# A change to a kernel

A Trainium2 kernel in raw Bass. Each change is traced through the code before it is run; then its result is given, and at the end why.

## The kernel

This version passes the check below. Parts that the changes do not touch are left out, as marked.

~~~python
from contextlib import ExitStack
from concourse import mybir
F32 = mybir.dt.float32
F16 = mybir.dt.float16
I32 = mybir.dt.int32
U32 = mybir.dt.uint32
ALU = mybir.AluOpType
ACT = mybir.ActivationFunctionType
X = mybir.AxisListType.X
P = 128
T = 2048
D = 512
KD = D // P
HID = 1376
KH = -(-HID // P)
# ... lines 16 to 18 left out
CH = 256
# ... lines 20 to 25 left out
TAPS = 4
NE = 8
ER = NE * LORA
RA = NE + ER
# ... lines 30 to 67 left out
def build(nc, A, out):
    with ExitStack() as ctx:
        def sb(name, shape, dt=F32, c=ctx):
            return c.enter_context(nc.sbuf_tensor(name, shape, dt))
        def ps(name, shape, c):
            return c.enter_context(nc.psum_tensor(name, shape, F32))
        def sems(names, c=ctx):
            return {n: c.enter_context(nc.semaphore(n)) for n in names.split()}
        x2_dram = nc.dram_tensor("x2_scratch", (T, D), F32, kind="Internal").ap()
        bt_dram = nc.dram_tensor("bt_scratch", (NCH, 1, (NS + KC) * CH), F32, kind="Internal").ap()
        wi_h = sb("wi_h", [P, KD, 2 * DI], F16)
        wi_l = sb("wi_l", [P, KD, 2 * DI], F16)
        wo = sb("wo", [P, KI, D])
        ba_h = sb("ba_h", [P, KD, D], F16)
        ba_l = sb("ba_l", [P, KD, D], F16)
        lb = sb("lb", [P, D])
        wx = sb("wx", [P, KI, RDT + 2 * NS])
        ra_h = sb("ra_h", [P, KD, RA], F16)
        ra_l = sb("ra_l", [P, KD, RA], F16)
# ... lines 87 to 93 stand in the diff
        h_l = sb("h_l", [P, KD, CH], F16)
        x2 = sb("x2", [P, TT, D])
        taps = sb("taps", [P, KI, TAPS + 1])
# ... lines 97 to 109 stand in the diff
            g_h = sb("g_h", [P, KD, HID], F16, layer0)
            g_l = sb("g_l", [P, KD, HID], F16, layer0)
            u_h = sb("u_h", [P, KD, HID], F16, layer0)
            u_l = sb("u_l", [P, KD, HID], F16, layer0)
            d_h = sb("d_h", [P, KH, D], F16, layer0)
            d_l = sb("d_l", [P, KH, D], F16, layer0)
            mod0 = sb("mod0", [P, 2, D], F32, layer0)
            scale0 = sb("scale0", [P, 2, KD], F32, layer0)
            shift0 = sb("shift0", [P, 2, KD], F32, layer0)
            ga_bias = sb("ga_bias", [P, D], F32, layer0)
            W0 = {"w0_h": w0_h, "w0_l": w0_l, "g_h": g_h, "g_l": g_l, "u_h": u_h, "u_l": u_l, "d_h": d_h, "d_l": d_l,
                  "mod0": mod0, "scale0": scale0, "shift0": shift0, "ga_bias": ga_bias}
            W0.update(W)
            with ExitStack() as c:
                layer_0(nc, A, x2_dram, W0, c, sb, ps, sems)
        with ExitStack() as c:
            layer_1(nc, A, x2_dram, bt_dram, out, W, c, sb, ps, sems)
def products(pe, out, left, right, first=True, last=True):
    n = len(left)
    for k, ((lh, ll), (rh, rl)) in enumerate(zip(left, right)):
        pe.matmul(out, lh, rh, start=(first and k == 0), stop=False)
        pe.matmul(out, lh, rl, start=False, stop=False)
        mm = pe.matmul(out, ll, rh, start=False, stop=(last and k == n - 1))
    return mm
def layer_0(nc, A, x2_dram, W, c, sb, ps, sems):
# ... lines 135 to 137 left out
    x1r = W["x2"]
    scaled = sb("scaled", [P, D], F32, c)
    h1_h, h1_l = W["h_h"], W["h_l"]
    h2_h = sb("h2_h", [P, KD, CH], F16, c)
    h2_l = sb("h2_l", [P, KD, CH], F16, c)
    hid_h = sb("hid_h", [P, KH, CH], F16, c)
    hid_l = sb("hid_l", [P, KH, CH], F16, c)
    RING = 3
    sil = sb("sil", [P, RING, CH], F32, c)
    hT = sb("hT", [P, TT, KD, P], F32, c)
    hid = sb("hid", [P, RING, CH], F32, c)
    stats = sb("stats", [P, TT, 6], F32, c)
    mv = sb("mv", [P, TT, 2], F32, c)
    veps = sb("veps", [P, TT], F32, c)
    rstd = sb("rstd", [P, TT], F32, c)
    wm = sb("wm", [P, KD, D], F32, c)
    stage = sb("stage1", [P, 2048], F32, c)
    bsum = sb("bsum", [P, 2 * DI], F32, c)
    msum = sb("msum1", [P, 2, D], F32, c)
# ... lines 157 to 163 stand in the diff
    early = [flat(W[n]).bitcast(F32)[:, j * 2048:(j + 1) * 2048] for n in ("wi_h", "wi_l") for j in range(2)]
    early += [flat(hid_h).bitcast(F32), flat(hid_l).bitcast(F32)]
    wmod = [W["wo"][:, j * KD:(j + 1) * KD] for j in range(2)] + [wm[:]]
    b_f, b_s = bsum[0:6 * LORA, 0:HID], flat(W["ba_h"])[0:6 * LORA, 0:HID]
    a_f, a_s = stage[0:6 * LORA, 0:2 * D], W["lb"][0:6 * LORA, :].bitcast(F16)
    d_f = flat(wm)[0:LK, 0:HID + D]
    da_s, db_s = flat(W["ba_l"])[0:LK, 0:HID], flat(W["ba_h"])[0:LK, HID:HID + D]
    silu_cb = stage[:, 2 * D:3 * D].rearrange("p (k q) -> p k q", k=KD)
    mask_sum, mask_on, blk32 = gate1[:, 0:KD * NB], gate1[:, KD * NB:2 * KD * NB], gate1[:, P:2 * P]
    picked = scaled[:].rearrange("p (m q) -> p m q", q=P)
    ps_t = ps("ps_t", [P, TT, KD, P], c)
    ps_gu = ps("ps_gu", [P, 4, 2, CH], c)
    ps_o = ps("ps_o", [P, TT, D], c)
    S = sems("x_loaded xb_done stats_done aggr_done veps_done rstd_done norm_done hT_done t_mm t_hi t_lo "
             "lin_mm o_used x1_done x1r_done gu_mm sil_done hid_done hid_hi hid_lo down_mm x2_done "
             "wm_loaded wm_used st_loaded st_pre st_hi st_used prep_step prep_sum prep_mm prep_read "
# ... lines 180 to 189 left out
    mod_at = (mod_bank, ps_o[:, 1], turn_bank[1], mod_bank, mod_bank, turn_bank[0])
# ... lines 191 to 203 left out
    def pair(q):
        tiles = (2 * q, 2 * q + 1) if q < DPAIRS - 1 else (2 * q,)
        piece = (0, 0, 1, 1, 2, 3)[q]
        rows = hid_rows(tiles[0])
        at = (tiles[0] - down_tiles[piece][0]) * D
        slot = SLOT[NP + piece]
        return tiles, piece, rows, slice(at, at + len(tiles) * D), early[slot][0:rows, at:at + len(tiles) * D]
    def pair_part(t, q):
        tiles, _, rows, _, _ = pair(q)
        return t[0:rows, tiles[0]:tiles[-1] + 1].rearrange("p k n -> p (k n)")
# ... lines 214 to 218 left out
    ga, gb = W["mod0"][:, 0, :], W["mod0"][:, 1, :]
# ... lines 220 to 226 left out
    def _(sp):
# ... lines 228 to 244 left out
        def down_piece(j):
# ... lines 246 to 248 left out
            rows = hid_rows(a)
            src = A["down_w"][a * P:a * P + (b - a - 1) * P + rows, :]
# ... lines 251 to 253 left out
            else:
                sp.dma_start(early[SLOT[n]][0:rows, 0:D], src).then_inc(stage_in[SLOT[n]], 16)
        sp.dma_start(cvec[:], A["c"]).then_inc(S["cvec_loaded"], 16)
        sp.dma_start(xa[:], x_v[0]).then_inc(S["x_loaded"], 16)
        sp.dma_start(W["ident"][:], A["ident"]).then_inc(W["const_loaded"], 16)
        sp.dma_start(blk32, A["blk32"]).then_inc(W["const_loaded"], 16)
# ... lines 260 to 268 left out
        sp.dma_start(W["ga_bias"][:], A["bias"].to_broadcast([P, D])).then_inc(S["bias_loaded"], 16)
# ... lines 270 to 293 left out
        def prep(k):
# ... lines 295 to 310 left out
            if k == 5:
                staged(7, A["router_A"], KD * RA)
                staged(8, A["lora_B"], D)
            if k == 6:
                sp.wait_ge(S["st_used"], 9)
                sp.dma_start(stage[32:34, 0:DI], A["conv_row"].to_broadcast([2, DI])).then_inc(S["st_loaded"], 16)
        def chunk(k):
            sp.wait_ge(S["t_mm"], value(k, 4, 3))
            if k == LASTK:
                sp.wait_ge(W["x2_stored"], 16)
# ... lines 321 to 323 left out
        def store(k):
            sp.wait_ge(S["x2_done"], value(k, TT, 1))
            sp.dma_start(x2_v[k], x1r[:]).then_inc(W["x2_stored"], 16)
# ... lines 327 to 336 left out
        sp.dma_start(W["wx"][:], A["W_x"]).then_inc(W["wx_loaded"], 16)
        sp.dma_start(W["taps"][:], A["conv"]).then_inc(W["wx_loaded"], 16)
        sp.dma_start(W["d_vec"][:], A["D"]).then_inc(W["wx_loaded"], 16)
        sp.dma_start(W["expert"][:], A["expert"]).then_inc(W["wx_loaded"], 16)
# ... lines 341 to 346 left out
        sp.wait_ge(W["wx_loaded"], 16 * 4)
    @block.tensor
    def _(pe):
        pe.wait_ge(W["const_loaded"], 32)
# ... lines 351 to 361 left out
        def modulation(i):
# ... lines 363 to 370 left out
            if MODS[i] in (2, 5):
                for k in range(KD):
                    mm = pe.matmul(mod_at[i], silu_cb[:, k, :], w[:, k], start=(k == 0), stop=(k == KD - 1))
            else:
                for q in range(KD):
                    for k in range(KD):
                        mm = pe.matmul(mod_at[i][:, q:q + 1], w[:, k, q * P:(q + 1) * P], W["silu_c"][:, 0, k:k + 1],
                                       start=(k == 0), stop=(k == KD - 1))
            mm.then_inc(S["wmod_used"], 1)
        def lora(n):
# ... lines 381 to 389 left out
            for a in range(0, HID, D):
                b = min(HID, a + D)
                mm = pe.matmul(ps_lora[:, a:b], a_s[:, at:at + P], b_s[:, a:b], start=True, stop=True)
            mm.then_inc(S["lora_mm"], 1)
        def down_lora(q):
            tiles, _, rows, _, _ = pair(q)
# ... lines 396 to 401 left out
            for j, k in enumerate(tiles):
                mm = pe.matmul(ps_o[0:rows, j], da_s[:, k * P:k * P + rows], db_s, start=True, stop=True)
            mm.then_inc(S["lora_mm"], 1)
        def linear(n, first):
            for t in range(TT):
# ... lines 407 to 410 left out
                products(pe, ps_o[:, t], [(h1_h[:, k, tok], h1_l[:, k, tok]) for k in range(KD)],
                         [(W["w0_h"][:, k], W["w0_l"][:, k]) for k in range(KD)]).then_inc(S["lin_mm"], 1)
        def gate_up(k, m):
            rows = hid_rows(m)
            cols = slice(m * P, m * P + rows)
            if m == 0:
                pe.wait_ge(S["t_lo"], k * (2 * TT) + (TT + 2 * TT))
            pe.wait_ge(S["hid_done"], k * KH + (m + 1))
            dst = ps_gu[0:rows, m % 4]
            right = [(h2_h[:, i], h2_l[:, i]) for i in range(KD)]
            products(pe, dst[:, 0], [(W["g_h"][:, i, cols], W["g_l"][:, i, cols]) for i in range(KD)], right)
            products(pe, dst[:, 1], [(W["u_h"][:, i, cols], W["u_l"][:, i, cols]) for i in range(KD)], right)\
                .then_inc(S["gu_mm"], 1)
        def prep(k):
            srcs = {0: (msum[:, 0], msum[:, 1]), 1: (msum[:, 0],), 2: (msum[:, 0],), 3: (bsum[:, 0:D], bsum[:, D:2 * D]),
# ... lines 426 to 436 stand in the diff
            pe.wait_ge(S["o_used"], k * (2 * TT) + ((1 if last else 3) + t))
            tok = slice(t * P, (t + 1) * P)
            left = [(hid_h[0:hid_rows(m), m, tok], hid_l[0:hid_rows(m), m, tok]) for m in range(KH)]
            right = [(W["d_h"][0:hid_rows(m), m], W["d_l"][0:hid_rows(m), m]) for m in range(KH)]
            products(pe, ps_o[:, t], left[:early], right[:early], True, False)
            for m in range(early, KH):
                pe.wait_ge(S["hid_lo"], k * KH + (m + 1 + HID_LAG))
                mm = products(pe, ps_o[:, t], left[m:m + 1], right[m:m + 1], False, m == KH - 1)
            mm.then_inc(S["down_mm"], 1)
        pe.wait_ge(S["act_begun"], 1)
        modulation(0)
        turn(0)
        lora(G0)
        modulation(1)
        pe.wait_ge(S["dve_begun"], 2)
        pe.matmul(ps_o[:, 0, 0:KD * NB], blk32, mask_sum, start=True, stop=True).then_inc(S["mask_mm"], 1)
# ... lines 453 to 487 left out
    def _(act):
# ... lines 489 to 504 left out
        def silu(k, m):
            rows = hid_rows(m)
            act.wait_ge(S["gu_mm"], value(k, KH, m))
            act.wait_ge(S["hid_done"], k * KH + (m + GU_LAG - HID_LAG + 1))
            nc.scalar.activation(sil[0:rows, m % RING], ps_gu[0:rows, m % 4, 0], ACT.Silu, scale=1.0 / WS)\
              .then_inc(S["sil_done"], 1)
        def hidden_high(k, m):
            rows = hid_rows(m)
# ... lines 513 to 515 left out
            nc.scalar.activation(hid_h[0:rows, m], hid[0:rows, m % RING], ACT.Copy).then_inc(S["hid_hi"], 1)
# ... lines 517 to 525 left out
        def router_high():
            act.wait_ge(S["st_loaded"], 16 * 8)
            for j in range(KD):
                op = nc.scalar.activation(W["ra_h"][:, j], stage[:, j * RA:(j + 1) * RA], ACT.Identity, scale=scale1[:, 1, j:j + 1])
# ... lines 530 to 557 left out
        nc.scalar.activation(W["silu_c"][:], cvec[:], ACT.Silu).then_inc(S["act_begun"], 1)
# ... lines 559 to 566 left out
            high_part(n)
        act.wait_ge(S["mod_done"], 5)
        high(1, 1, h2_h)
        for n in range(U0, NP):
            high_part(n)
        act.wait_ge(S["d_loaded"], 16)
        nc.scalar.activation(da_s, d_f[:, 0:HID], ACT.Copy, scale=LS).then_inc(S["lora_hi"], 1)
        nc.scalar.activation(db_s, d_f[:, HID:], ACT.Copy, scale=LS).then_inc(S["lora_hi"], 1)
        for k in range(LASTK):
            gate_ups(k, False)
            high(k * 2 + 3, 1, h2_h)
        gate_ups(LASTK, True)
    @block.gpsimd
    def _(pool):
# ... lines 581 to 587 stand in the diff
        def low_part(n):
            pool.wait_ge(S["stage_hi"], n)
            _, _, cols, _, hi, lo = pieces[n]
            nc.gpsimd.tensor_tensor(lo, early[SLOT[n]][:, 0:cols], hi, ALU.subtract).then_inc(S["stage_lo_p"], 1)
        def down_low(q):
            pool.wait_ge(S["stage_hi"], NP + q)
            nc.gpsimd.tensor_tensor(pair_part(W["d_l"], q), pair(q)[4], pair_part(W["d_h"], q), ALU.subtract).then_inc(S["stage_lo_p"], 1)
        def add_bias(n):
            pool.wait_ge(S["x_loaded"], n * 16 + 16)
            pool.wait_ge(S["x1_done"], n * TT)
            nc.gpsimd.tensor_tensor(xb[:], xa[:], W["ga_bias"][:].unsqueeze(1).to_broadcast([P, TT, D]), ALU.add)\
              .then_inc(S["xb_done"], 1)
        def inv_std(e):
            pool.wait_ge(S["aggr_done"], e * TT + TT)
            nc.gpsimd.tensor_tensor(veps[:], mv[:, :, 1], W["epsilon"][:], ALU.add).then_inc(S["veps_done"], 1)
            pool.wait_ge(S["veps_done"], e + 1)
            nc.gpsimd.tensor_tensor(rstd[:], veps[:], W["mhalf"][:, 0:TT], ALU.pow).then_inc(S["rstd_done"], 1)
        def hidden_low(k, m):
            rows = hid_rows(m)
            pool.wait_ge(S["hid_hi"], value(k, KH, m))
            nc.gpsimd.tensor_tensor(hid_l[0:rows, m], hid[0:rows, m % RING], hid_h[0:rows, m], ALU.subtract)\
              .then_inc(S["hid_lo"], 1)
        def keep_x1(n, first):
            pool.wait_ge(S["x1_done"], n * TT + TT)
            if not first:
                pool.wait_ge(W["x2_stored"], n * 16)
            pool.sem_inc(W["met_pool"], 1)
# ... lines 615 to 636 left out
    def _(dve):
# ... lines 638 to 640 left out
        def statistics(e, src):
            for t in range(TT):
                nc.vector.bn_stats(stats[:, t], src[:, t]).then_inc(S["stats_done"], 1)
            for t in range(TT):
                dve.wait_ge(S["stats_done"], e * TT + (t + 1))
                dve.sem_inc(W["met_dve"], 1)
# ... lines 647 to 657 left out
        def hidden(k, m):
            rows = hid_rows(m)
            dve.wait_ge(S["sil_done"], value(k, KH, m))
            dve.wait_ge(S["hid_lo"], k * KH + (m + 1))
            nc.vector.scalar_tensor_tensor(hid[0:rows, m % RING], ps_gu[0:rows, m % 4, 1], 1.0 / WS,
                                           sil[0:rows, m % RING], ALU.mult, ALU.mult).then_inc(S["hid_done"], 1)
        def add_linear(n, first):
            for t in range(TT):
                dve.wait_ge(S["lin_mm"], n * TT + (t + 1))
                nc.vector.tensor_tensor(scaled[:], ps_o[:, t], ga, ALU.mult).then_inc(S["o_used"], 1)
# ... lines 668 to 675 left out
        def add_swiglu(k, t, last):
            dve.wait_ge(S["down_mm"], k * TT + (t + 1 + TT))
            nc.vector.tensor_tensor(scaled[:], ps_o[:, t], gb, ALU.mult).then_inc(S["o_used"], 1)
# ... lines 679 to 681 left out
            nc.vector.scalar_tensor_tensor(x1r[:, t], scaled[:], 1.0, x1r[:, t], ALU.mult, ALU.add,
                                           accum_out=W["x2_sum"][:, at:at + 1]).then_inc(S["x2_done"], 1)
# ... lines 684 to 695 left out
        def mod_sum(no, slot):
            dve.wait_ge(S["wm_loaded"], 16 * (no + 1))
            stepped(weighted_sum(msum[:, slot], [wm[:, k] for k in range(KD)], [W["silu_c"][:, 1, k:k + 1] for k in range(KD)]))
            dve.sem_inc(S["wm_used"], 1)
            dve.sem_inc(S["prep_sum"], 1)
        def diagonal(dst, src):
            stepped(nc.vector.tensor_tensor(picked, src, W["ident"][:].unsqueeze(1).to_broadcast([P, KD, P]), ALU.mult))
            stepped(nc.vector.tensor_reduce(dst, picked, X, ALU.add))
        def adaln(m, t):
            reads[0] += 1
            dve.wait_ge(S["prep_mm"], reads[0])
# ... lines 707 to 731 left out
        def wout(a):
            dve.wait_ge(S["st_loaded"], 16 * (5 + a))
            stepped(nc.vector.tensor_tensor(W["wo"][:, 4 * a:4 * a + 4], stage[:].rearrange("p (k n) -> p k n", n=D),
                                            gate1[:].unsqueeze(1).to_broadcast([P, 4, D]), ALU.mult))
            dve.sem_inc(S["st_used"], 1)
        def in_bias():
            for t in range(TT):
                reads[0] += 1
                dve.wait_ge(S["prep_mm"], reads[0])
                diagonal(W["b_in"][:, t * KD:(t + 1) * KD], ps_t[:, t])
                dve.sem_inc(S["prep_read"], 1)
        def split_row(dst, src, high, scale=WS):
# ... lines 744 to 746 left out
        def gate_bias():
            reads[0] += 2
            dve.wait_ge(S["prep_mm"], reads[0])
            split_row(W["gb"], ps_t[0:2].rearrange("p t k q -> p (t k q)"), scaled[0:2].bitcast(F16))
            dve.sem_inc(S["prep_read"], 2)
        def base_times():
            dve.wait_ge(S["st_loaded"], 16 * 7)
            v = stage[:].rearrange("p (k n) -> p k n", n=D)
            nc.vector.tensor_tensor(v, v, gate1[:].unsqueeze(1).to_broadcast([P, KD, D]), ALU.mult).then_inc(S["st_pre"], 1)
        def split_low(no, high, low, w):
            dve.wait_ge(S["st_hi"], no)
            for k in range(KD):
                op = nc.vector.scalar_tensor_tensor(low[:, k], stage[:, k * w:(k + 1) * w], scale1[:, 1, k:k + 1], high[:, k],
                                                    ALU.mult, ALU.subtract)
            stepped(op)
        def row_sum(dst, w):
            stepped(weighted_sum(dst, [stage[:, k * w:(k + 1) * w] for k in range(KD)], [shift1[:, 1, k:k + 1] for k in range(KD)]))
            dve.sem_inc(S["st_used"], 1)
            dve.sem_inc(S["prep_sum"], 1)
# ... lines 766 to 771 stand in the diff
            if k == 0:
                if m == 3:
                    mod_sum(0, 0)
                if m == 6:
                    mod_sum(1, 1)
                if m == 10:
                    adaln(0, 0)
                    adaln(1, 1)
            if k in (1, 2):
                if m == 2:
                    mod_sum(k + 1, 0)
                if m in (3, 9):
                    win_low(2 * (k - 1) + (m == 9))
                if m in (5, 10):
# ... lines 786 to 801 left out
            if k == 5:
                if m == 2:
                    base_times()
                if m == 5:
                    split_low(KD + 1, W["ba_h"], W["ba_l"], D)
                if m == 6:
                    row_sum(msum[:, 0], D)
                if m == 9:
                    split_low(KD + 2, W["ra_h"], W["ra_l"], RA)
                if m == 10:
                    row_sum(msum[:, 1, 0:RA], RA)
                    row_bias(W["bb"], 64, D)
            if k == 6:
                if m == 3:
                    dve.wait_ge(S["st_loaded"], 16 * 9)
# ... lines 817 to 823 stand in the diff
            if k == 7 and m == 6:
                dve.wait_ge(W["wx_loaded"], 16 * 4)
                stepped(nc.vector.tensor_scalar(W["taps"][:], W["taps"][:], 0.5, None, ALU.mult))
            if k == 7 and m == 10:
                gate_bias()
        def adaln_0(i):
            m = MODS[i]
            dve.wait_ge(S["wmod_used"], i + 1)
            src = mod_at[i]
            if m in (2, 5):
                dst = W["mod0"][:, m // 3, :]
                stepped(nc.vector.tensor_scalar(scaled[:], src, 0.0, 2.0, ALU.is_ge, ALU.mult))
                stepped(nc.vector.tensor_copy(dst, src))
                stepped(nc.vector.scalar_tensor_tensor(dst, dst, -1.0, dst, ALU.mult, ALU.max))
# ... lines 838 to 845 left out
            nc.vector.scalar_tensor_tensor(low, src, LS, low, ALU.mult, ALU.subtract).then_inc(S["lora_split"], 1)
        def add_lora(n):
            dve.wait_ge(stage_in[SLOT[n]], slot_use(n))
            dve.wait_ge(S["lora_mm"], n if n == G0 else n - 1)
            st = early[SLOT[n]][:, 0:HID]
            nc.vector.scalar_tensor_tensor(st, st, WS, ps_lora[:, 0:HID], ALU.mult, ALU.add).then_inc(S["stage_pre"], 1)
        def low_part(n):
            dve.wait_ge(S["stage_hi"], n)
            _, _, cols, _, hi, lo = pieces[n]
            nc.vector.tensor_tensor(lo, early[SLOT[n]][:, 0:cols], hi, ALU.subtract).then_inc(S["stage_lo"], 1)
        def add_down_lora(q):
            tiles, piece, rows, _, st = pair(q)
            n = NP + piece
            dve.wait_ge(stage_in[SLOT[n]], slot_use(n))
# ... lines 860 to 865 stand in the diff
        statistics(0, xa)
        dve.wait_ge(S["act_begun"], 2)
        normalise(0, xa)
        lora_low(1, a_s[4 * LORA:6 * LORA, :], a_f[4 * LORA:6 * LORA, :])
        lora_low(2, b_s[2 * LORA:4 * LORA, :], b_f[2 * LORA:4 * LORA, :])
        adaln_0(0)
        dve.wait_ge(stage_in[0], 16)
        nc.vector.tensor_reduce(mask_sum, early[0].bitcast(I32).rearrange("p (b w) -> p b w", w=32), X, ALU.add).then_inc(S["dve_begun"], 1)
        adaln_0(1)
        dve.wait_ge(S["mask_mm"], 1)
        nc.vector.tensor_scalar(mask_on, ps_o[:, 0, 0:KD * NB], 0.0, None, ALU.is_gt).then_inc(S["dve_begun"], 1)
        dve.wait_ge(S["dve_begun"], 3)
        dve.sem_inc(S["stage_lo"], 1)
# ... lines 879 to 881 left out
        nc.vector.scalar_tensor_tensor(blocks, blocks, WS, mask_on.unsqueeze(2).to_broadcast([P, KD * NB, 32]), ALU.mult, ALU.mult)\
# ... lines 883 to 890 left out
        nc.vector.scalar_tensor_tensor(W["ga_bias"][:], W["mod0"][:, 0, :], WS, W["ga_bias"][:], ALU.mult, ALU.mult).then_inc(W["bias_done"], 1)
        dve.wait_ge(W["bias_done"], 1)
        nc.vector.tensor_tensor(xb[:], xb[:], W["ga_bias"][:].unsqueeze(1).to_broadcast([P, TT, D]), ALU.add).then_inc(S["xb_done"], 1)
# ... lines 894 to 938 left out
def layer_1(nc, A, x2_dram, bt_dram, out, W, c, sb, ps, sems):
    xa = sb("xn", [P, TT, D], F32, c)
    x3, h3_h, h3_l = W["x2"], W["h_h"], W["h_l"]
    taps, d_vec, expert = W["taps"], W["d_vec"], W["expert"]
# ... lines 943 to 950 left out
    h4_h = sb("h4_h", [P, KD, CH], F16, c)
    h4_l = sb("h4_l", [P, KD, CH], F16, c)
# ... lines 953 to 985 left out
    minus = sb("minus", [P, P], F16, c)
    nmr = sb("nmr", [P, TT], F32, c)
    rl = sb("rl", [P, TT, RA], F32, c)
    top = sb("top", [P, TT, 8], F32, c)
    top_at = sb("top_at", [P, TT, 8], U32, c)
    at = sb("at", [P, TT, 2], F32, c)
# ... lines 992 to 1000 left out
    ps_m = ps("ps_m", [P, 2, D], c)
    ps_s = ps("ps_s", [P, D], c)
    ps_o = ps("ps_o1", [P, D], c)
    S = sems("w1_loaded begun made diag_more aneg_done "
             "xa_loaded x3_loaded nms_a nms_b aggr_a veps_a rstd_a nm_a nmr_a norm_a "
             "stats_b aggr_b veps_b rstd_b nm_b nmr_b norm_b "
             "t3_mm t3_hi t3_lo gate_mm gate_th gate_sg x_mm xw_done conv_pe tanh_done u_done wx_mm ss_in ss_mm pad_done "
# ... lines 1008 to 1013 left out
    b_in = (S["b_0"], S["b_1"], S["b_2"], S["b_3"])
# ... lines 1015 to 1039 left out
    def x_bank(m, first=False):
        if first:
            return (ps_m[:, 0], ps_m[:, 1], ps_s, ps_h[:, 0], ps_h[:, 1])[m % 5][:, 0:CH]
        return ps_m[:, m % 3, 0:CH] if m % 3 < 2 else ps_s[:, 0:CH]
# ... lines 1044 to 1047 left out
    def dt_bank(m):
        return ps_m[:, m // 2 % 2, m % 2 * CH:(m % 2 + 1) * CH]
    def gate_bank(m, first):
        if first and m in (2, 3):
            return (ps_o, ps_s)[m - 2][:, 0:CH]
        return ps_m[:, m // 2 % 2, m % 2 * CH:(m % 2 + 1) * CH]
    def gate_pair(m):
        return ps_m[:, m // 2 % 2].rearrange("p (k t) -> p k t", k=2)
    def base_bank(t):
        return ps_s if t else ps_o
    def mid_bank(n):
        return ps_s[:, 0:TT * P] if n is None else ps_m[:, 0, 0:TT * P]
    def wx_bank(first):
        return (ps_o if first else ps_m[:, 1])[0:RDT + 2 * NS, 0:CH]
    def t3_bank(t):
        return ps_m[:, 0] if t else ps_s[:]
# ... lines 1064 to 1067 left out
    def _(sp):
# ... lines 1069 to 1074 left out
        def spread_b(n, first):
# ... lines 1076 to 1078 left out
            for q in range(4):
                if not first:
                    sp.wait_ge(S["dbu_done"], (n - 1) * STEPS + (NS + BQ * q + BQ))
                sp.dma_start(b_all[:, BQ * q:BQ * q + BQ, :],
                             bt_dram[n][:, BQ * q * CH:(BQ * q + BQ) * CH].to_broadcast([P, BQ * CH])
                             .rearrange("p (s t) -> p s t", s=BQ)).then_inc(b_in[q], 16)
                if q == 0:
                    if not first:
                        sp.wait_ge(S["hc_done"], n * (NDG * KC))
                    sp.dma_start(c_all[:], bt_dram[n][:, NS * CH:].to_broadcast([P, KC * CH])
# ... lines 1089 to 1107 left out
        sp.wait_ge(W["x2_stored"], 16 * NCH)
# ... lines 1109 to 1123 left out
    def _(pe):
# ... lines 1125 to 1129 left out
        def turn_in(n, t, dst, t_mm, norm, last=False):
# ... lines 1131 to 1141 left out
        def turn_in_b(p, t):
            pe.wait_ge(*((S["t4_lo"], p * TT + 1) if t else (S["x3_done"], p * TT + TT)))
            turn_in(p, t, ps_o, S["t4_mm"], S["norm_b"])
# ... lines 1145 to 1151 left out
        def x_tile(n, m, first):
# ... lines 1153 to 1167 left out
            products(pe, x_bank(m, first), [(W["wi_h"][:, k, cols], W["wi_l"][:, k, cols]) for k in range(KD)], h3)\
                .then_inc(S["x_mm"], 1)
        def gate_tile(n, m, first=False):
            if first and m > 1:
                if m == 3:
                    take_s(S["gate_sg"], 4)
            elif m == 0:
                pe.wait_ge(S["u_done"], n * KI + (KI - 1))
            elif m == 2:
                pe.wait_ge(S["dt_abs"], n * KI + KI)
            elif m == 4:
                pe.wait_ge(S["dt_abs"], n * KI + KI - 2)
                if n > 1:
                    pe.wait_ge(S["mid_in"], n - 1)
            elif m == 6:
                pe.wait_ge(S["dt_abs"], n * KI + KI)
                pe.wait_ge(S["gate_sg"], n * KI + 4)
# ... lines 1185 to 1191 stand in the diff
                pe.wait_ge(S["gate_sg"], n * KI + 2)
            if m > 2 and m % 2 == 0:
                pe.wait_ge(S["dt_abs"], n * KI + (m - 2))
            pe.matmul(dt_bank(m), w_dt[:, m * P:(m + 1) * P], tsb[:], start=True, stop=True)\
                .then_inc(S["dt_mm"], 1)
        def wx(n):
            pe.wait_ge(S["u_done"], n * KI + KI)
            for k in range(KI):
                mm = pe.matmul(wx_bank(False), W["wx"][:, k], u[:, k, :], start=(k == 0), stop=(k == KI - 1))
            mm.then_inc(S["wx_mm"], 1)
        def wx_first(k):
            pe.wait_ge(S["u_done"], k + 1)
            mm = pe.matmul(wx_bank(True), W["wx"][:, k], u[:, k, :], start=(k == 0), stop=(k == KI - 1))
            if k == KI - 1:
                mm.then_inc(S["wx_mm"], 1)
        def turn_ss(n):
            take_s(S["ssn_done"], n * 2 + 2)
            pe.wait_ge(S["ss_in"], n + 1)
            pe.sem_inc(W["met_pe"], 1)
            for t in range(TT):
                tr = pe.transpose(ps_s[:, t * 64:(t + 1) * 64], ss_t[:, t * P:(t + 1) * P], W["ident"][0:64, 0:64])
            tr.then_inc(S["ss_mm"], 1)
        def turn_tsb(n):
            take_s(S["b0_done"], n + 1)
            pe.sem_inc(W["met_pe"], 1)
            for t in range(TT):
                pe.transpose(ps_s[0:RDT + NS + KC, t * P:(t + 1) * P], ssn[:, t, 0:RDT + NS + KC], W["ident"][:])
            pe.matmul(ps_s[:, CH:CH + NS], W["ident"][:, 0:1].to_broadcast([P, P]), ssn[:, 0, RDT:RDT + NS], start=True, stop=True)\
                .then_inc(S["tsb_mm"], 1)
        def convolve(n, m, first=False):
            pe.wait_ge(S["xw_done"], n * (3 * KI) + (3 * m + 3))
            if first:
                pe.wait_ge(*((S["made"], MADE_DIAG[m]) if m < DG else (S["diag_more"], ((m - DG) // 2 + 1) * TAPS)))
            elif n == 1 and m == 1:
                pe.wait_ge(S["made"], MADE_DIAG[3])
# ... lines 1227 to 1233 stand in the diff
            for t in range(TT):
                for j in range(DG):
                    tr = pe.matmul(ps_h[:, t, j * P:(j + 1) * P], ab[:, g * DG + j, t * P:(t + 1) * P], W["ident"][:], is_transpose=True,
                                   start=False, stop=False, skip_group_check=True)
            tr.then_inc(S["init_done"], 1)
        def add_h(i, s, first):
            begin, last = s % NS == 0, s % NS == KC - 1
            pe.wait_ge(S["hc_done"], on_pool_before(i, s) + 1)
            for t in range(TT):
                if begin and not (first and s == 0):
                    pe.wait_ge(S["hT_used"], added_at(i, s - 1, t) if s else added_at(i - 1, STEPS - 1, t))
                for j in range(DG):
                    tr = pe.matmul(ps_h[:, t, j * P:(j + 1) * P], h[:, s % RING, j, t * P:(t + 1) * P], W["ident"][:],
                                   is_transpose=True, start=(begin and j == 0), stop=last, skip_group_check=True)
# ... lines 1248 to 1269 left out
        def out_projection(p, q, first=False):
# ... lines 1271 to 1278 left out
            for k in (2 * part, 2 * part + 1):
                mm = pe.matmul(ps_o[:], y[:, k, tok], W["wo"][:, k], start=(k == 0), stop=(k == KI - 1))
            if part == 3:
                mm.then_inc(S["wo_mm"], 1)
        def out_projection_last(part, t):
            if part == 0 and t == 0:
                pe.wait_ge(S["gate_sg"], NCH * KI)
            if t == 0 or part > 1:
                pe.wait_ge(S["y_done"], value(LASTC, KI // 2, part))
            tok = slice(t * P, (t + 1) * P)
            for k in (2 * part, 2 * part + 1):
                mm = pe.matmul(ps_m[:, t], y[:, k, tok], W["wo"][:, k], start=(k == 0), stop=(k == KI - 1))
            if part == 3:
                mm.then_inc(S["wo_mm"], 1)
        def experts_last():
            for t in range(TT):
# ... lines 1295 to 1301 stand in the diff
                pe.matmul(ps_m[:, t], mid_t[:, t], W["lb"][:], start=False, stop=True).then_inc(S["base_mm"], 1)
        def router(p, last=False):
            for t in range(TT):
                if last:
                    pe.wait_ge(S["t4_lo"], p * TT + (t + 1))
                    if t == 0:
                        pe.wait_ge(S["out_done"], p * TT)
# ... lines 1309 to 1315 stand in the diff
                take_s(S["mid_in"], p + 1)
            else:
                pe.wait_ge(S["dt_abs"], n * KI + KI - 2)
            pe.wait_ge(S["mid_done"], p + 1)
            for t in range(TT):
                tr = pe.transpose(mid_bank(n)[:, t * P:(t + 1) * P], mid[:, t, :], W["ident"][:])
            tr.then_inc(S["mid_mm"], 1)
        def experts(p, q):
            t, part = q // 2, q % 2
            tok = slice(t * P, (t + 1) * P)
            left = [(h4_h[:, k, tok], h4_l[:, k, tok]) for k in range(KD)]
            right = [(W["ba_h"][:, k], W["ba_l"][:, k]) for k in range(KD)]
            if part == 0:
                if t == 0:
                    pe.wait_ge(S["rl_done"], p + 1)
                else:
                    take_s(S["out_done"], value(p, TT, 1))
# ... lines 1333 to 1339 stand in the diff
            pe.matmul(base_bank(t)[:], ident_ws[:], x3[:, t], start=False, stop=False)
        def lora(p, t):
            pe.wait_ge(S["mid_in"], p + 1)
            pe.matmul(base_bank(t)[:], mid_t[:, t], W["lb"][:], start=False, stop=True).then_inc(S["base_mm"], 1)
        def iteration(i, p, n, first, second):
            for s in range(STEPS):
                st = s % NS
                if st == JOIN_AT + 1:
                    turn_h(i, s - 2)
                elif st == JOIN_AT + 2:
                    turn_h(i, s - 1)
                elif st > JOIN_AT + 2:
                    turn_h(i, s)
                if first:
# ... lines 1354 to 1371 left out
                for t in at_slot(T4_AT, s) if p is not None else ():
                    take_high(p, t, ps_o, h4_h, S["t4_hi"], S["t4_mm"])
# ... lines 1374 to 1477 left out
    def _(act):
# ... lines 1479 to 1531 left out
        def low(done, t, mm, lo, dst, src):
            act.wait_ge(mm, done)
            nc.scalar.activation(dst[:, :, t * P:(t + 1) * P], src.rearrange("p (k q) -> p k q", k=KD), ACT.Copy)\
              .then_inc(lo, 1)
        def high(done, t, mm, hi, dst, src):
            act.wait_ge(mm, done)
            nc.scalar.activation(dst[:, :, t * P:(t + 1) * P], src.rearrange("p (k q) -> p k q", k=KD), ACT.Copy)\
              .then_inc(hi, 1)
        def x_in(n, m, first):
# ... lines 1541 to 1546 left out
            bias = W["b_in"][:, m:m + 1]
            nc.scalar.activation(xw[:, m % 2, TAPS - 1:], x_bank(m, first), ACT.Identity, scale=1.0 / WS, bias=bias)\
              .then_inc(S["xw_done"], 1)
            act.wait_ge(S["xw_done"], n * (3 * KI) + (3 * m + 1))
            nc.scalar.activation(hist[:, m], x_bank(m, first)[:, CH - TAPS + 1:CH], ACT.Identity, scale=1.0 / WS, bias=bias)\
              .then_inc(S["xw_done"], 1)
        def x_tanh(n, m, first):
# ... lines 1554 to 1563 left out
            nc.scalar.activation(th[:, m % 2], u[:, m] if first and on_dve(m) else x_bank(m, first), ACT.Tanh).then_inc(S["tanh_done"], 1)
        def gate_tanh(i, m):
            act.wait_ge(S["gate_mm"], value(i, KI, m + 1))
# ... lines 1567 to 1571 left out
        def gate_tanh_first(m):
            act.wait_ge(S["gate_mm"], value(0, KI, m))
            act.wait_ge(S["gate_sg"], 2)
            nc.scalar.activation(th[:, m % 2], gate_bank(m, True), ACT.Tanh, scale=0.5 / WS).then_inc(S["gate_th"], 1)
        def dt_abs(n, m, first=False):
# ... lines 1577 to 1583 left out
            two = ps_m[:, m // 2 % 2].rearrange("p (k t) -> p k t", k=2)
# ... lines 1585 to 1595 left out
        def d_u(n, g):
            act.wait_ge(S["dt_done"], n * 2 + (g + 1))
            for j in range(DG):
                m = g * DG + j
                op = nc.scalar.activation(ab[:, m], u[:, m], ACT.Copy, scale=d_vec[:, m:m + 1])
            op.then_inc(S["du_done"], 1)
        def ss_in(n, first=False):
# ... lines 1603 to 1613 left out
        def router_in(p):
            act.wait_ge(S["ra_mm"], p + 1)
            nc.scalar.activation(rl[:].rearrange("p t w -> p (t w)"), ps_o[:, 0:TT * RA], ACT.Copy, scale=1.0 / WS)\
# ... lines 1617 to 1634 left out
        def base_out(p, t):
            act.wait_ge(S["base_mm"], value(p, TT, t))
            nc.scalar.activation(x3[:, t], base_bank(t)[:], ACT.Copy, scale=1.0 / WS).then_inc(S["out_done"], 1)
# ... lines 1638 to 1648 left out
        def others(i, p, n, first, s):
# ... lines 1650 to 1697 left out
            if p is not None:
                for t in T4_AT.get(s, ()):
                    high(p * 4 + 2 * t + 1, t, S["t4_mm"], S["t4_hi"], h4_h, ps_o[:])
                for t in at_slot(T4_AT, s):
                    low(p * 4 + 2 * t + 2, t, S["t4_mm"], S["t4_lo"], h4_l, ps_o[:])
# ... lines 1703 to 1741 left out
        nc.scalar.activation(nms_a[:], W["x2_sum"][:], ACT.Copy, scale=-1.0 / (D * ROOT)).then_inc(S["nms_a"], 1)
# ... lines 1743 to 1781 left out
    def _(pool):
        def db(i, s, first):
            g, st = s // NS, s % NS
            if st % BQ == 0 and g == 0:
                pool.wait_ge(b_in[st // BQ], i * 16 + 16)
# ... lines 1787 to 1790 left out
            nc.gpsimd.tensor_tensor(dbu[:, s % AHEAD, :, 1:], dtu[:, :, 1:],
                                    b_all[:, st, 1:].unsqueeze(1).to_broadcast([P, DG, CH - 1]), ALU.mult).then_inc(S["dbu_done"], 1)
# ... lines 1793 to 1800 left out
        def first_inputs(n, g):
            pool.wait_ge(S["dtu_done"], n * 2 + (g + 1))
            pool.wait_ge(S["b0_done"], n + 1)
            pool.sem_inc(W["met_pool"], 1)
            steps = slice(g * NS, (g + 1) * NS)
            op = nc.gpsimd.tensor_tensor(fold[:, steps, :], dtu[:, :, 0].unsqueeze(1).to_broadcast([P, NS, DG]),
                                         b0[:].unsqueeze(2).to_broadcast([P, NS, DG]), ALU.mult)
# ... lines 1808 to 1815 left out
        def weigh_h(i, s):
# ... lines 1817 to 1819 left out
            nc.gpsimd.tensor_tensor(h[:, s % RING], h[:, s % RING], c_all[:, s % NS, :].unsqueeze(1).to_broadcast([P, DG, CH]),
                                    ALU.mult).then_inc(S["hc_done"], 1)
        def inv_std_last(t):
            one = slice(t, t + 1)
            pool.wait_ge(S["aggr_b"], LASTC * TT + (t + 1))
            nc.gpsimd.tensor_tensor(veps[:, one], mv[:, t, 1:2], W["epsilon"][:, one], ALU.add).then_inc(S["veps_b"], 1)
# ... lines 1826 to 1831 left out
        def inv_std(n, aggr, var, nms, ve, rs, nm_done, nmr_done):
            pool.wait_ge(aggr, n * TT + TT)
            nc.gpsimd.tensor_tensor(veps[:], var[:], W["epsilon"][:], ALU.add).then_inc(ve, 1)
# ... lines 1835 to 1845 left out
        def rms_pow(n):
            pool.wait_ge(S["ms_done"], n * 2 + 2)
            pool.sem_inc(W["met_pool"], 1)
# ... lines 1849 to 1852 left out
        def dt_add(n, g, first=False):
# ... lines 1854 to 1861 left out
        def weigh(p):
            pool.wait_ge(S["weigh_step"], p * 6 + 1)
            pool.wait_ge(S["e2_done"], p * 4 + 4)
            pool.sem_inc(W["met_pool"], 1)
            for t in range(TT):
                for b in range(2):
                    nc.gpsimd.tensor_scalar(wd[:, b, t], expert[:], at[:, t, b:b + 1], w12[:, b, t:t + 1],
# ... lines 1869 to 1872 left out
            nc.gpsimd.tensor_tensor(mid.rearrange("p t (e r) -> p t e r", e=NE),
                                    rl[:, :, NE:].rearrange("p t (e r) -> p t e r", e=NE),
                                    wd[:, 0].unsqueeze(3).to_broadcast([P, TT, NE, LORA]), ALU.mult).then_inc(S["mid_done"], 1)
# ... lines 1876 to 1913 left out
        for m in (4, 6, 5, 7):
            for tap in range(TAPS):
                nc.gpsimd.tensor_scalar(diag_t[:, m, tap], W["ident"][:], taps[:, m, tap:tap + 1], None, ALU.mult)\
# ... lines 1917 to 1928 left out
    def _(dve):
# ... lines 1930 to 1965 left out
        def make_u(n, m, first=False):
# ... lines 1967 to 1969 left out
            nc.vector.scalar_tensor_tensor(u[:, m], th[:, m % 2], 1.0, u[:, m] if first and on_dve(m) else x_bank(m, first), ALU.add, ALU.mult).then_inc(S["u_done"], 1)
        def convolve_first(m):
            dve.wait_ge(S["xw_done"], 3 * m + 3)
            done = MADE_CONV[m] - TAPS
            nc.vector.tensor_scalar(u[:, m], xw[:, 1, 0:CH], taps[:, m, 0:1], taps[:, m, TAPS:TAPS + 1], ALU.mult, ALU.add)\
              .then_inc(S["made"], 1)
            for tap in range(1, TAPS):
                dve.wait_ge(S["made"], done + tap)
                nc.vector.scalar_tensor_tensor(u[:, m], xw[:, 1, tap:tap + CH], taps[:, m, tap:tap + 1], u[:, m], ALU.mult, ALU.add)\
                  .then_inc(S["made"], 1)
        def diagonals(m):
            for tap in range(TAPS):
                nc.vector.tensor_scalar(diag_t[:, m, tap], W["ident"][:], taps[:, m, tap:tap + 1], None, ALU.mult)\
# ... lines 1983 to 1991 left out
        def mean_squares(n):
            dve.wait_ge(S["sq_done"], n * 2 + 2)
            dve.sem_inc(W["met_dve"], 1)
# ... lines 1995 to 1997 left out
        def rms_apply(n):
            dve.wait_ge(S["rms_done"], n + 1)
            wide = ps_s[:, 0:TT * 64].rearrange("p (t w) -> p t w", t=TT)
            nc.vector.tensor_tensor(ssn[:, :, 0:RDT], wide[:, :, 0:RDT], rms[:, :, 0:1].to_broadcast([P, TT, RDT]), ALU.mult)\
              .then_inc(S["ssn_done"], 1)
            for t in range(TT):
                op = nc.vector.tensor_tensor(ssn[:, t, RDT:].rearrange("p (b s) -> p b s", b=2),
                                             wide[:, t, RDT:].rearrange("p (b s) -> p b s", b=2),
                                             rms[:, t, 1:3].unsqueeze(2).to_broadcast([P, 2, NS]), ALU.mult)
            op.then_inc(S["ssn_done"], 1)
        def weigh_last():
# ... lines 2009 to 2012 left out
            dve.sem_inc(W["met_dve"], 1)
            for t in range(TT):
                for b in range(2):
                    nc.vector.tensor_scalar(wd[:, b, t], expert[:], at[:, t, b:b + 1], None, ALU.is_equal).then_inc(S["weigh_step"], 1)
# ... lines 2017 to 2023 left out
            nc.vector.tensor_tensor(wd[:], wd[:], w12[:].unsqueeze(3).to_broadcast([P, 2, TT, NE]), ALU.mult)\
# ... lines 2025 to 2028 left out
            nc.vector.tensor_tensor(mid.rearrange("p t (e r) -> p t e r", e=NE),
                                    rl[:, :, NE:].rearrange("p t (e r) -> p t e r", e=NE),
                                    wd[:, 0].unsqueeze(3).to_broadcast([P, TT, NE, LORA]), ALU.mult).then_inc(S["mid_done"], 1)
# ... lines 2032 to 2040 left out
        def add_out_projection(p, t):
            dve.wait_ge(S["wo_mm"], value(p, TT, t))
            dve.wait_ge(S["x3_loaded"], p * 16 + 16)
            nc.vector.scalar_tensor_tensor(x3[:, t], ps_o[:], 1.0, x3[:, t], ALU.mult, ALU.add,
                                           accum_out=x3_sum[:, t:t + 1]).then_inc(S["x3_done"], 1)
        def choose(p):
            dve.wait_ge(S["rl_done"], p + 1)
            dve.sem_inc(W["met_dve"], 1)
            for t in range(TT):
                nc.vector.max(top[:, t], rl[:, t, 0:NE]).then_inc(S["top_done"], 1)
            for t in range(TT):
                dve.wait_ge(S["top_done"], p * TT + (t + 1))
                dve.sem_inc(W["met_dve"], 1)
# ... lines 2054 to 2126 left out
        for t in range(TT):
# ... lines 2128 to 2130 left out
            nc.vector.tensor_tensor(x3[:, t], ps_m[:, t], x3[:, t], ALU.add).then_inc(S["x3_done"], 1)
# ... lines 2132 to 2134 left out
            dve.sem_inc(W["met_dve"], 1)
# ... lines 2136 to 2140 left out
        for t in range(TT):
            dve.wait_ge(S["base_mm"], value(LASTC, TT, t))
            nc.vector.scalar_tensor_tensor(x3[:, t], ps_m[:, t], 1.0 / WS, x3[:, t], ALU.mult, ALU.add).then_inc(S["out_done"], 1)
def kernel(**inputs):
# ... lines 2145 to 2147 left out
    I = {k: np.asarray(v) for k, v in inputs.items()}
# ... lines 2149 to 2154 left out
    for at in (0, 2 * LORA, 4 * LORA):
        lora_d[at:at + LORA, 0:HID] = I["L0_ffn_down_a"]
        lora_d[at:at + LORA, HID:] = I["L0_ffn_down_b"].T
    arrays = {
# ... lines 2159 to 2176 left out
        "blk32": np.kron(np.eye(P // 32, dtype=np.float32), np.ones((32, 32), np.float32)),
        "expert": np.tile(np.arange(NE, dtype=np.float32), (P, 1)),
# ... lines 2179 to 2193 left out
~~~

## The check

Each version is built for the chip and then run in the instruction-level simulator with its race detector on. The run must end, and the outputs must be finite and agree with the reference within bounds. A version can fail by a data race, a semaphore race, a deadlock, NaN or inf, wrong values, a read of memory that it has not written, or a refusal by the build. The simulator fills memory that was never written with NaN and refuses most reads of bytes that still belong to an earlier tile.

## Change 1, to the kernel above

~~~diff
--- before.py
+++ after.py
@@ -87,7 +87,7 @@
         ident = sb("ident", [P, P])
         mhalf = sb("mhalf", [P, 8])
         epsilon = sb("epsilon", [P, TT])
-        ones = sb("ones", [P, CH], F16)
+        sel = sb("sel", [P, 2 * CH + P], F16)
         b_in = sb("b_in", [P, KI])
         silu_c = sb("silu_c", [P, 2, KD])
         h_h = sb("h_h", [P, KD, CH], F16)
@@ -97,13 +97,12 @@
         d_vec = sb("d_vec", [P, KI])
         expert = sb("expert", [P, NE])
         rows = sb("rows", [P, DI], F16)
-        rb = sb("rb", [2, RA], F16)
         x2_sum = sb("x2_sum", [P, NCH * TT])
         W = {"wi_h": wi_h, "wi_l": wi_l, "wo": wo, "ba_h": ba_h, "ba_l": ba_l, "lb": lb,
              "wx": wx, "ra_h": ra_h, "ra_l": ra_l, "ident": ident, "mhalf": mhalf,
-             "epsilon": epsilon, "ones": ones, "b_in": b_in, "silu_c": silu_c, "h_h": h_h, "h_l": h_l, "x2": x2,
-             "taps": taps, "d_vec": d_vec, "expert": expert, "gb": rows[0:2, :], "cb": rows[32:34, :], "bb": rows[64:66, 0:D], "rb": rb[:], "x2_sum": x2_sum}
-        W.update(sems("const_loaded wx_loaded mhalf_set bias_done x2_stored met_dve met_pe met_pool"))
+             "epsilon": epsilon, "sel": sel, "rows": rows, "b_in": b_in, "silu_c": silu_c, "h_h": h_h, "h_l": h_l, "x2": x2,
+             "taps": taps, "d_vec": d_vec, "expert": expert, "gb": rows[0:2, :], "cb": rows[32:34, :], "bb": rows[64:66, 0:D], "rb": rows[64:66, D:D + RA], "x2_sum": x2_sum}
+        W.update(sems("const_loaded wx_loaded mhalf_set sel_set bias_done x2_stored met_dve met_pe met_pool"))
         with ExitStack() as layer0:
             w0_h = sb("w0_h", [P, KD, D], F16, layer0)
             w0_l = sb("w0_l", [P, KD, D], F16, layer0)
@@ -157,7 +156,7 @@
     gate1 = sb("gate1", [P, D], F32, c)
     scale1 = sb("scale1", [P, 2, KD], F32, c)
     shift1 = sb("shift1", [P, 2, KD], F32, c)
-    all_one = sb("all_one", [P, P], F32, c)
+    all_one = sb("all_one", [P, 1], F32, c)
     cvec = sb("cvec", [P, 2, KD], F32, c)
     def flat(t):
         return t[:].rearrange("p k n -> p (k n)")
@@ -426,11 +425,11 @@
                     4: (msum[:, 0], msum[:, 1]), 5: (msum[:, 0],), 6: (msum[:, 1, 0:RA],),
                     7: (bsum[:, 2 * D:3 * D], bsum[:, 3 * D:])}[k]
             pe.wait_ge(S["prep_sum"], prep_before(min(k, LASTK - 1) + 1))
-            pe.wait_ge(W["mhalf_set"], 5)
+            pe.wait_ge(W["mhalf_set"], 4)
             pe.wait_ge(*((S["t_lo"], (2 * NCH + 2) * TT) if k == LASTK else (S["hT_done"], (2 * k + 3) * TT)))
             for t, src in enumerate(srcs):
                 dst = ps_t[:, t].rearrange("p k q -> p (k q)")[:, 0:src.shape[-1]]
-                pe.matmul(dst, all_one[:], src, start=True, stop=True).then_inc(S["prep_mm"], 1)
+                pe.matmul(dst, all_one[:].to_broadcast([P, P]), src, start=True, stop=True).then_inc(S["prep_mm"], 1)
         def down(k, t, last):
             early = KH - 3
             pe.wait_ge(S["hid_lo"], k * KH + (early + HID_LAG))
@@ -581,7 +580,6 @@
         nc.gpsimd.memset(W["mhalf"][:, 0:3 * TT], -0.5).then_inc(W["mhalf_set"], 1)
         nc.gpsimd.memset(W["mhalf"][:, 3 * TT:], -1.0).then_inc(W["mhalf_set"], 1)
         nc.gpsimd.memset(W["epsilon"][:], LN_EPS).then_inc(W["mhalf_set"], 1)
-        nc.gpsimd.memset(W["ones"][:], 1.0).then_inc(W["mhalf_set"], 1)
         nc.gpsimd.memset(all_one[:], 1.0).then_inc(W["mhalf_set"], 1)
         pool.wait_ge(W["mhalf_set"], 4)
         pool.sem_inc(S["hid_lo"], HID_LAG)
@@ -766,6 +764,7 @@
         def row_bias(dst, lo, w):
             reads[0] += 1
             dve.wait_ge(S["prep_mm"], reads[0])
+            dve.wait_ge(W["sel_set"], 5)
             split_row(dst, ps_t[lo:lo + 2, 0].rearrange("p k q -> p (k q)")[:, 0:w], scaled[lo:lo + 2].bitcast(F16)[:, 0:w])
             dve.sem_inc(S["prep_read"], 1)
         def prep(k, m):
@@ -817,7 +816,7 @@
                     stepped(nc.vector.scalar_tensor_tensor(W["lb"][:], stage[:, 0:D], 2.0 * WS, gate1[:], ALU.mult, ALU.mult))
                     dve.sem_inc(S["st_used"], 1)
                 if m == 10:
-                    row_bias(W["rb"], 0, RA)
+                    row_bias(W["rb"], 64, RA)
             if k == 7 and m == 3:
                 dve.wait_ge(S["st_loaded"], 16 * 10)
                 split_row(W["cb"], stage[32:34, 0:DI], scaled[32:34].bitcast(F16), 0.5)
@@ -860,6 +859,11 @@
             dve.wait_ge(S["lora_mm"], 2 * KD + q + 1)
             nc.vector.scalar_tensor_tensor(st, st, WS, ps_o[0:rows, 0:len(tiles)].rearrange("p t n -> p (t n)"), ALU.mult, ALU.add)\
               .then_inc(S["stage_pre"], 1)
+        nc.vector.memset(W["sel"][:].bitcast(F32), 0.0).then_inc(W["sel_set"], 1)
+        nc.vector.memset(W["rows"][:].bitcast(F32), 0.0).then_inc(W["sel_set"], 1)
+        dve.wait_ge(W["sel_set"], 2)
+        for j in range(3):
+            nc.vector.memset(W["sel"][32 * j:32 * j + 2, j * CH:min((j + 1) * CH, 2 * CH + P)], 1.0).then_inc(W["sel_set"], 1)
         dve.wait_ge(S["act_begun"], 1)
         nc.vector.tensor_copy(silu_cb, W["silu_c"][:, 0, :].unsqueeze(2).to_broadcast([P, KD, P])).then_inc(S["dve_begun"], 1)
         dve.wait_ge(S["x_loaded"], 16)
@@ -1185,7 +1189,7 @@
             cols = slice(DI + m * P, DI + (m + 1) * P)
             dst = gate_bank(m, first)
             products(pe, dst, [(W["wi_h"][:, k, cols], W["wi_l"][:, k, cols]) for k in range(KD)], h3, True, False)
-            pe.matmul(dst, W["gb"][:, m * P:(m + 1) * P], W["ones"][0:2, :], start=False, stop=True).then_inc(S["gate_mm"], 1)
+            pe.matmul(dst, W["rows"][:, m * P:(m + 1) * P], W["sel"][:, 0:CH], start=False, stop=True).then_inc(S["gate_mm"], 1)
         def dt_tile(n, m, first=False):
             if m == 0:
                 pe.wait_ge(S["tsb_done"], n + 1)
@@ -1227,7 +1231,7 @@
                 pe.wait_ge(S["diag_more"], DG * TAPS)
             for tap in range(TAPS):
                 pe.matmul(x_bank(m, first), diag_t[:, m, tap], xw[:, m % 2, tap:tap + CH], start=(tap == 0), stop=False)
-            pe.matmul(x_bank(m, first), W["cb"][:, m * P:(m + 1) * P], W["ones"][32:34, :], start=False, stop=True)\
+            pe.matmul(x_bank(m, first), W["rows"][:, m * P:(m + 1) * P], W["sel"][:, CH:2 * CH], start=False, stop=True)\
                 .then_inc(S["conv_pe"], 1)
         def init_acc(i, g):
             pe.wait_ge(S["du_done"], i * NDG + (g + 1))
@@ -1295,7 +1299,7 @@
                 tok = slice(t * P, (t + 1) * P)
                 products(pe, ps_m[:, t], [(h4_h[:, k, tok], h4_l[:, k, tok]) for k in range(KD)],
                          [(W["ba_h"][:, k], W["ba_l"][:, k]) for k in range(KD)], True, False)
-                pe.matmul(ps_m[:, t], W["ones"][64:66, 0:P], W["bb"], start=False, stop=False)
+                pe.matmul(ps_m[:, t], W["sel"][:, 2 * CH:], W["rows"][:, 0:D], start=False, stop=False)
             turn_mid(LASTC, None)
             pe.wait_ge(S["mid_in"], NCH)
             for t in range(TT):
@@ -1309,7 +1313,7 @@
                 tok = slice(t * P, (t + 1) * P)
                 products(pe, ps_o[:, t * RA:(t + 1) * RA], [(h4_h[:, k, tok], h4_l[:, k, tok]) for k in range(KD)],
                          [(W["ra_h"][:, k], W["ra_l"][:, k]) for k in range(KD)], True, False)
-                mm = pe.matmul(ps_o[:, t * RA:(t + 1) * RA], W["ones"][0:2, 0:P], W["rb"], start=False, stop=True)
+                mm = pe.matmul(ps_o[:, t * RA:(t + 1) * RA], W["sel"][:, 2 * CH:], W["rows"][:, D:D + RA], start=False, stop=True)
             mm.then_inc(S["ra_mm"], 1)
         def turn_mid(p, n):
             if n is None:
@@ -1333,7 +1337,7 @@
                 products(pe, base_bank(t)[:], left[:2], right[:2], True, False)
                 return
             products(pe, base_bank(t)[:], left[2:], right[2:], False, False)
-            pe.matmul(base_bank(t)[:], W["ones"][64:66, 0:P], W["bb"], start=False, stop=False)
+            pe.matmul(base_bank(t)[:], W["sel"][:, 2 * CH:], W["rows"][:, 0:D], start=False, stop=False)
         def tokens(p, t):
             if p == 0:
                 pe.wait_ge(S["nms_a"], 2)
~~~

### Trace

Step 1. The hunks in order.
- `ones` [P, 256] F16 becomes `sel` [P, 2*CH+P] = [128, 640] F16.
- The `rb` tensor goes. Its name becomes `rows[64:66, D:D+RA]`. `rows` and `sel` enter `W`, and semaphore `sel_set` is new.
- `all_one` shrinks from [P, P] to [P, 1] F32.
- PE `prep` waits `mhalf_set` 4 instead of 5 and broadcasts `all_one` as the stationary operand.
- One Pool memset with its increment goes.
- `row_bias` gains `dve.wait_ge(W["sel_set"], 5)`.
- `rb` is now built from partitions 64:66 of `ps_t`.
- DVE gains five memsets at its start.
- Five bias matmuls (gate, convolution, `experts_last`, router, `experts`) contract over 128 partitions instead of 2.

Step 2. Space. `sel` takes 1280 bytes per partition against 512 for `ones`, so 768 more. `rb` frees 2*RA bytes, since a two-row tensor still reserves its bytes on every partition. In layer 0 `all_one` drops from 512 to 4 bytes, freeing 508. Growth falls only in layer 1, at 768 - 2*RA. LORA is in a left-out line, and so are many allocations, so no total can be formed; the growth is under 1 KiB.

Step 3. Does `rows[64:66, D:D+RA]` fit, and is it clear of `bb`? `bb` is `rows[64:66, 0:D]`, columns 0 to 511; `rb` begins at 512. `stage[32:34, 0:DI]` and `bsum[:, 3 * D:]` go with DI = 1024 and KI = 8 (`h`/`gate` tiles m up to 7). `stage` is 2048 wide and holds KD * RA, so RA <= 512 and D + RA <= 1024. The slices are disjoint and in bounds.

Step 4. `mhalf_set`. Increments now: two `mhalf` memsets, `epsilon`, `all_one`, in all 4. Formerly there were 5, with `all_one` last. PE `wait_ge(W["mhalf_set"], 4)` therefore needs all four, `all_one` among them. `pool.wait_ge(W["mhalf_set"], 4)` formerly came with five increments issued; it now also demands all four, and all precede it on Pool's own queue. Both can be met. Could an unprinted wait still ask for 5? No printed line does; the left-out lines are not decidable.

Step 5. The broadcast operand. `all_one[:].to_broadcast([P, P])` has partition step one row and a zero step in the free dimension. The SBUF page of the Trainium skill says that partitions come from dim 0 and later dims are element steps, so 128 columns each read the same element. It is F32 against F32 `msum`/`bsum`. `turn_tsb` uses the same shape with `W["ident"][:, 0:1].to_broadcast([P, P])` as stationary. Every output partition gets the column sum as before.

Step 6. The DVE memsets. `W["sel"][:].bitcast(F32)` is 320 words; `W["rows"][:].bitcast(F32)` is 512 words. Both counts are whole, and zero is the same bits. Then `dve.wait_ge(W["sel_set"], 2)`: only two increments have been issued by then, so 2 means both zero fills are complete. The loop:
- j = 0: partitions 0:2, columns 0:256.
- j = 1: partitions 32:34, columns 256:512.
- j = 2: partitions 64:66, columns 512:min(768, 640) = 512:640.
The three regions are disjoint from one another and ordered after the zero fill. Values 3, 4, 5 follow. Start partitions are 0, 32 and 64, and memset has no SBUF tensor input, so the two-quadrant hang does not arise. No other engine increments `sel_set` in the printed lines, so value 5 means all five done.

Step 7. Could the zero fill of `rows` land after a bias row is written? The writers are `split_row` calls: `bb` at k = 5, m = 10; `rb` at k = 6, m = 10; `cb` at k = 7, m = 3; `gb` at k = 7, m = 10. The first two go through `row_bias`, which waits `sel_set` 5 ahead of `split_row`. The `cb` and `gb` calls carry no such wait, yet they come later on the same queue, behind a wait that already saw 5. The Vector page says that the DRAIN alone does not make same-engine dependence safe; here the semaphore was waited on, so the order holds.

Step 8. `row_bias(W["rb"], 64, RA)`. Source: `ps_t[64:66, 0]`, columns 0:RA. PE's prep(6) writes `dst` over all 128 output partitions with width `src.shape[-1]` = RA, so partitions 64 and 65 hold the sum. Scratch is `scaled[64:66]`, the form `bb` already uses. Source, scratch and destination share partitions 64:66. The body of `split_row` is left out (744 to 746); it already takes starts 0, 32 and 64, and RA is only a narrower width at 64.

Step 9. The matmuls, by value.
- Gate: stationary `rows[:, m*P:(m+1)*P]`, 128 by 128; moving `sel[:, 0:256]`, ones only on partitions 0 and 1. Result: rows 0 + 1, which is `gb` high plus low.
- Convolution: `sel[:, 256:512]`, ones on 32 and 33. Result: `cb`.
- `experts` and `experts_last`: stationary `sel[:, 512:640]` selects partitions 64 and 65, moving `rows[:, 0:512]`. Result: `bb`.
- Router: the same stationary, moving `rows[:, 512:512+RA]`. Result: `rb`.
For m = 7 the gate reads columns 896:1024, the last. Output shapes are unchanged: CH, CH, D, D, RA. All operands are F16. The accumulate flags stay the same, so the `has_written` bits are treated as before.

Step 10. Zero times what? All 128 partitions of `rows` are now read, so an unwritten element would fail the run as a read of memory that it has not written. The memset covers all 1024 columns of every partition, and `sel` is filled over all 640. The remaining rows hold finite biases or zeros, and 0 times a finite value adds nothing. Columns 512+RA on of partitions 64:66 are zero from the memset.

Step 11. Is PE ordered after these DVE writes? PE never waits on `sel_set`. Each read lies in layer 1. The new exposure is the convolution, which now also reads `gb` rows, written at k = 7, m = 10 by DVE. It waits `xw_done`, behind x tiles, and `made` or `diag_more`; DVE's own `convolve_first` and `diagonals` increments come later on the DVE queue than `gate_bias`, which is itself `stepped`. DVE had seen `sel_set` 5 earlier, so any later DVE increment carries the fills too. `convolve(first)` waiting `MADE_DIAG[m]` meets such increments. The Block end between the layers is in left-out lines and is not relied on.

Step 12. Forgotten users. Every printed use of `W["ones"]` is replaced or gone, and no printed use of `all_one` besides prep and its memset remains. Left-out lines cannot be checked.

Step 13. Weighing. Nothing printed fails. The riskiest new access is the full-height read of `rows` by `pe.matmul(x_bank(m, first), W["rows"]...)`. It is closed for content by `nc.vector.memset(W["rows"][:].bitcast(F32), 0.0)` and for order by `dve.wait_ge(W["sel_set"], 5)` in `row_bias`, followed by DVE's later increments. The residual risk is space in layer 1 and an unprinted `mhalf_set` wait. The forecast is a pass.

Verdict before the run: it passes the check (chance of passing: 86 in 100).

### Result

The version passed the check. It also gave the right result on a Trainium2 chip.

## Why change 1 passed

A near version failed with a data race:

~~~text
RaceCondition: Serialization hazard (Pool instruction with Q7 core 2 writing SBUF partitions 32-47 then Pool instruction with Q7 core 0 writing SBUF partitions 32-47): the earlier instruction is Pool instruction #10 and engine Pool is only synchronized with Pool instructions through #9 when the current instruction issues; two Q7 cores both reading, or both writing, the same 16 SBUF partitions at the same time can corrupt data and hang the Pool engine (seen on trn2 hardware). Make the Pool engine wait for the earlier instruction's completion before it issues the current one.
Earlier instruction:
[cut]
~~~

From that version to this one (the hunks that bear on the fault; one other is left out):

~~~diff
--- before.py
+++ after.py
@@ -582,9 +582,5 @@
         nc.gpsimd.memset(W["epsilon"][:], LN_EPS).then_inc(W["mhalf_set"], 1)
         nc.gpsimd.memset(all_one[:], 1.0).then_inc(W["mhalf_set"], 1)
-        nc.gpsimd.memset(W["sel"][:], 0.0).then_inc(W["mhalf_set"], 1)
-        nc.gpsimd.memset(W["rows"][:], 0.0).then_inc(W["mhalf_set"], 1)
-        pool.wait_ge(W["mhalf_set"], 5)
-        for j in range(3):
-            nc.gpsimd.memset(W["sel"][32 * j:32 * j + 2, j * CH:min((j + 1) * CH, 2 * CH + P)], 1.0).then_inc(W["mhalf_set"], 1)
+        pool.wait_ge(W["mhalf_set"], 4)
         pool.sem_inc(S["hid_lo"], HID_LAG)
         def low_part(n):
@@ -769,5 +765,5 @@
             reads[0] += 1
             dve.wait_ge(S["prep_mm"], reads[0])
-            dve.wait_ge(W["mhalf_set"], 6)
+            dve.wait_ge(W["sel_set"], 5)
             split_row(dst, ps_t[lo:lo + 2, 0].rearrange("p k q -> p (k q)")[:, 0:w], scaled[lo:lo + 2].bitcast(F16)[:, 0:w])
             dve.sem_inc(S["prep_read"], 1)
@@ -864,4 +860,9 @@
             nc.vector.scalar_tensor_tensor(st, st, WS, ps_o[0:rows, 0:len(tiles)].rearrange("p t n -> p (t n)"), ALU.mult, ALU.add)\
               .then_inc(S["stage_pre"], 1)
+        nc.vector.memset(W["sel"][:].bitcast(F32), 0.0).then_inc(W["sel_set"], 1)
+        nc.vector.memset(W["rows"][:].bitcast(F32), 0.0).then_inc(W["sel_set"], 1)
+        dve.wait_ge(W["sel_set"], 2)
+        for j in range(3):
+            nc.vector.memset(W["sel"][32 * j:32 * j + 2, j * CH:min((j + 1) * CH, 2 * CH + P)], 1.0).then_inc(W["sel_set"], 1)
         dve.wait_ge(S["act_begun"], 1)
         nc.vector.tensor_copy(silu_cb, W["silu_c"][:, 0, :].unsqueeze(2).to_broadcast([P, KD, P])).then_inc(S["dve_begun"], 1)
~~~

The easiest place to break was filling `sel` and `rows`. The three one-fills start at partitions 0, 32 and 64.

In the near version Pool did this work. Its six full-height memsets were followed by `pool.wait_ge(W["mhalf_set"], 5)`, which covers only the first five, so `memset(W["rows"][:], 0.0)` could still be running. That memset starts at partition 0, so core 2 writes partitions 32 to 47. The one-fill of `sel[32:34]` starts at 32, so its core 0 writes the same partitions.

The message does not name the lines. Instruction #10 is likely the `rows` memset, because synchronisation reaches only #9, and the second is likely the j = 1 fill. Both tensors differ, so no byte overlaps; the rule, from the message, is about two cores on the same 16 partitions.

Here all five memsets stand on `nc.vector`, which has no Q7 cores. The four memsets left in Pool's printed prologue all start at partition 0. On VectorE, `dve.wait_ge(W["sel_set"], 2)` orders the ones after both zero fills, and `dve.wait_ge(W["sel_set"], 5)` stands before the first printed `split_row` into `rows`. The matmuls over 128 partitions then read zeros from `sel` outside the chosen pair and written, finite values from `rows`, and the outputs agreed in the simulator and on the chip.

The trace in hindsight. Steps 6, 7 and 10 decided it: zeros first, ones after value 2, rows after value 5, every byte written. The trace never asked why the fills stand on VectorE, so the Q7 hazard went unexamined.

Step 11 calls `gate_bias` "itself `stepped`", but its printed lines show no `stepped`: after a wait they hold `split_row` and `sem_inc(S["prep_read"], 2)`; any stepping lies in left-out lines. It also relied on the `diagonals` increment, whose line is left out. Its "The new exposure is the convolution" is too narrow: all five bias matmuls now read every partition of `rows`, so the router and `experts` matmuls also newly read the `gb` and `cb` rows.

Step 2's "Growth falls only in layer 1" is unproven: the sum of layer 0's tensor sizes changes by 768 - 508 - 2*RA = 260 - 2*RA bytes, and LORA is not printed. It shrinks only if RA exceeds 130.

The result settles, for this build and these runs, the doubts on space and on an unprinted `mhalf_set` wait.

To carry over. When GpSimd memsets at different start partitions follow one another, check that each wait covers every earlier memset touching the same 16 partitions through another core, even in another tensor. When such fills move to VectorE, check that its waits order zeros, ones and later row writes.
